# A change to a kernel

A Trainium2 kernel in raw Bass. Each change is traced through the code before it is run; then its result is given, and at the end why.

## The inputs

From the reference program:

~~~python
kernel_name = 'mk_gnn_preln_d2_gnn_r8_32d1f5'
~~~

The reference program's inputs, by name, type and shape:

~~~text
x: float32 [12500, 128]
src: int32 [200000]
dst: int32 [200000]
edge_type_4: int32 [200000]
edge_weight: float32 [200000]
L0_gnn_W1: float32 [4, 128, 128]
L0_gnn_root1: float32 [128, 128]
L0_gnn_b1: float32 [128]
L0_gnn_W2: float32 [4, 128, 128]
L0_gnn_root2: float32 [128, 128]
L0_gnn_b2: float32 [128]
L1_gnn_W: float32 [128, 128]
L1_gnn_b: float32 [128]
~~~

## The kernel

This version passes the check below. Parts that the changes do not touch are left out, as marked.

~~~python
import concourse.bass as bass
from concourse import mybir
from contextlib import ExitStack
P = 128
CG = 4
UG = 4
UC = CG * UG
RING = 4
NSLOT = RING * UC
W = 48
# ... lines 11 to 16 stand in the diff
    fp32, bf16, i32 = mybir.dt.float32, mybir.dt.bfloat16, mybir.dt.int32
    ALU, ACT, AX = mybir.AluOpType, mybir.ActivationFunctionType, mybir.AxisListType.X
    REDUCE_MAX = bass.bass_isa.ReduceOp.max
    N, D = x.shape
    E = src.shape[0]
    R = W1.shape[0]
    RD = R * D
    NT = -(-N // P)
    last_rows = N - (NT - 1) * P
    ACC = max(NT * P, N + W)
    C = -(-E // P)
    tail_edges = E - (C - 1) * P
    NG = -(-C // CG)
    NU = -(-NG // UG)
    NI = -(-NU // RING)
    last_units = NU - (NI - 1) * RING
    last_chunks = C - (NU - 1) * UC
    CT = -(-C // P)
    MB = -(-CT // 4)
# ... lines 36 to 41 stand in the diff
    LIST_LOADS = (CT > 1) + (rest > 0) + 1 + (tail_edges < P)
    assert NT % BT == 0 and RING == XR
    assert D == P and RD == 512 and NU == NT and NT % 2 == 0 and last_units == 2 and NI > 4
    assert NG <= 512 and MB >= 4 and CT > 1 and NSLOT <= P and NG > (NU - 1) * UG + 2
    table0 = nc.dram_tensor("table0", (N, D), fp32, kind="Internal").ap()
    table1 = nc.dram_tensor("table1", (NT * P, RD), fp32, kind="Internal").ap()
    table2 = nc.dram_tensor("table2", (NT * P, 2 * D), fp32, kind="Internal").ap()
    gathered = (table0, table1.rearrange("n (r d) -> (n r) d", d=D), table2.rearrange("n (a d) -> (n a) d", d=D))
    ctx = ExitStack()
    with ctx:
        def sb(name, shape, dt=fp32):
            return ctx.enter_context(nc.sbuf_tensor(name, shape, dt))
        def sem(name):
            return ctx.enter_context(nc.semaphore(name))
        acc = sb("acc", [P, ACC])
        src_col, code_col = sb("src_col", [P, C], i32), sb("code_col", [P, C], i32)
        key_col, rel, key0 = sb("key_col", [P, C]), sb("rel", [P, C]), sb("key0", [P, C])
        type_col = sb("type_col", [P, C], bf16)
        w_col, sw_col = sb("w_col", [P, C]), sb("sw_col", [P, C])
        base_f = sb("base_f", [P, NG])
        base_i = sb("base_i", [1, NG], i32)
# ... lines 63 to 68 stand in the diff
        gwindow = win[:, 0:RD]
        lists = [win[:, a * CT * P:(a + 1) * CT * P] for a in range(4)]
        sums = sb("sums", [P, 2, UG, RW])
        x_rows = sb("x_rows", [P, XR, D])
        h_rows = sb("h_rows", [P, XR, D])
        hT = sb("hT", [P, 2, P])
        tile_T = sb("tile_T", [P, 2, P])
        st = sb("st", [P, 2, RD])
        gagg = st[:, 0, :]
        first_f = st[:, 1, 0:P]
        W1s, W2s = sb("W1s", [P, R, D]), sb("W2s", [P, R, D])
        W3s, W3T = sb("W3s", [P, D]), sb("W3T", [P, D])
        root1s, root2s = sb("root1s", [P, D]), sb("root2s", [P, D])
        b1s, b2s = sb("b1s", [P, 1]), sb("b2s", [P, 1])
        b3z, b3row = sb("b3z", [P, D]), sb("b3row", [P, D])
        ident = sb("ident", [P, P])
        zeros = sb("zeros", [P, P])
        row0 = sb("row0", [P, P])
        iota = sb("iota", [P, RD])
        eps = sb("eps", [P, 1])
        stats = sb("stats", [P, 2, BT, 6])
        mv = sb("mv", [P, 2, BT, 2])
        std, rstd, shift = (sb(n, [P, 2, BT]) for n in ("std", "rstd", "shift"))
        ext, extg = sb("ext", [P, 5]), sb("extg", [P, 5])
        extm, extb = sb("extm", [5, 1]), sb("extb", [5, P])
        wscale = sb("wscale", [P, 1])
        small = sb("small", [1, 4])
        flag = sb("flag", [1, 1], i32)
        gtmp = sb("gtmp", [P, 6])
        bank = [ctx.enter_context(nc.psum_tensor(f"bank{k}", [P, 512], fp32)) for k in range(8)]
        list_ps, first_ps, base_ps, w3_ps, ext_ps, extg_ps = bank[4:8], bank[3], bank[0], bank[5], bank[6], bank[7]
        half_ps, mix_ps, wide_ps, own0_ps, turn_ps = bank[0:4], bank[4], bank[5], bank[6], bank[7]
        own_ps = turn_ps[:, P:2 * P]
        agg_ps, fin_ps, end_ps = bank[0:4], bank[4:6], bank[7]
        HC = UC // 2
        iota_ps = bank[6][:, 0:W]
        match_ps = bank[6][:, 64:64 + HC * W].rearrange("p (c w) -> p c w", w=W)
        s_first, s_first_f, s_first_t = sem("s_first"), sem("s_first_f"), sem("s_first_t")
        s_list = [sem(f"s_list{k}") for k in range(4)]
        s_weights = sem("s_weights")
        s_const, s_const_d = sem("s_const"), sem("s_const_d")
        s_cast_a, s_cast_d = sem("s_cast_a"), sem("s_cast_d")
        s_turned = sem("s_turned")
        s_copied_d, s_copied_a = sem("s_copied_d"), sem("s_copied_a")
        s_base, s_base_c = sem("s_base"), sem("s_base_c")
        s_ext, s_ext_t, s_ext_b, s_extg = sem("s_ext"), sem("s_ext_t"), sem("s_ext_b"), sem("s_extg")
        s_flag = sem("s_flag")
        s_w3, s_w3c = sem("s_w3"), sem("s_w3c")
        s_clear = sem("s_clear")
        s_step = sem("s_step")
        s_hold = sem("s_hold")
# ... lines 120 to 125 stand in the diff
        s_hturn, s_hT, s_own0, s_own0_add = (sem(n) for n in ("s_hturn", "s_hT", "s_own0", "s_own0_add"))
        s_prep, s_fin, s_fin_a, s_fin_d = (sem(n) for n in ("s_prep", "s_fin", "s_fin_a", "s_fin_d"))
        s_own, s_own_sb, s_zero = sem("s_own"), sem("s_own_sb"), sem("s_zero")
        s_load = [sem(f"s_load{k}") for k in range(2)]
        s_hload = [sem(f"s_hload{k}") for k in range(2)]
        s_x, s_tabled = [sem(f"s_x{b}") for b in range(NB)], [sem("s_tabled_a"), sem("s_tabled_b")]
        s_stored = [sem("s_stored0"), sem("s_stored1")]
        s_gidx, s_grow = sem("s_gidx"), sem("s_grow")
        s_gs, s_gwindow, s_gagg, s_gagg_sb, s_gmix, s_gacc = (
            sem(n) for n in ("s_gs", "s_gwindow", "s_gagg", "s_gagg_sb", "s_gmix", "s_gacc"))
        def wait(eng, s, v):
            if isinstance(v, int) and v <= 0:
                return
            eng.wait_ge(s, v)
        def hold(eng, at=None):
            if not isinstance(at, int):
                eng.sem_inc(s_hold)
        def first(b, n):
            return isinstance(b, int) and b < n
        def units(unit, first_unit=0):
            for u in range(first_unit, NU):
                unit(u // RING, u % RING)
        def fours(eng, tile):
            for v in range(XR):
                tile(v, v, 0)
            with eng.Fori(1, NT // XR) as i:
                for v in range(XR):
                    tile(i * XR + v, v, i)
            for v in range(NT % XR):
                tile(NT // XR * XR + v, v, NT // XR)
        def groups_of(u):
            return range(UG) if not isinstance(u, int) else range(min(UG, NG - u * UG))
        def chunks_of(u):
            return UC if not isinstance(u, int) else min(UC, C - u * UC)
        def group_chunks(u, q):
            return CG if not isinstance(u, int) else min(CG, C - (u * UG + q) * CG)
        def columns(t, n=1):
            return acc[:, bass.ds(t * P, n * P)]
        def row_base(r, slot):
            v, k = divmod(slot, UC)
            last = v < last_units - 1 or (v == last_units - 1 and k < last_chunks)
            return 16 * r * (NI - 1 + last)
        def pairs_of(s):
            return len(range(s, NT // 2, 2))
        def stored_by(r, s, n):
            return 16 * ((0, NT // 2, NT // 2 + pairs_of(s))[r] + n)
        def loaded_by(t, n):
# ... lines 173 to 178 stand in the diff
            return half_ps[t - (NT - 2)] if isinstance(t, int) and t >= NT - 2 else wide_ps
        def block(b):
            return acc[:, b * BT * P:(b + 1) * BT * P].rearrange("p (t d) -> p t d", d=D)
        def block_parts(b):
            if b < NB - 1:
                return [(0, BT, P)]
# ... lines 185 to 192 left out
        def _(eng):
            first_edges = src[0:P * P].rearrange("(p e) -> p e", e=P)
            eng.dma_start(first_f.bitcast(i32), first_edges).then_inc(s_first, 16)
            def load_block(b):
                for lo, hi, n in block_parts(b):
                    eng.dma_start(block(b)[0:n, lo:hi, :],
                                  x[(b * BT + lo) * P:(b * BT + hi - 1) * P + n, :].rearrange("(t p) d -> p t d", p=n)
# ... lines 200 to 202 left out
            for a, arr in ((1, src), (2, dst), (0, etype), (3, weight)):
                to = lists[a] if arr is weight else lists[a].bitcast(i32)
                eng.dma_start(to[:, 0:full].rearrange("p (t e) -> p t e", e=P),
                              arr[0:full * P].rearrange("(t p e) -> p t e", p=P, e=P)).then_inc(s_list[a], 16)
                if rest:
                    eng.dma_start(to[0:rest, full:full + P],
                                  arr[full * P:(C - 1) * P].rearrange("(p e) -> p e", e=P)).then_inc(s_list[a], 16)
                eng.dma_start(to[rest:rest + 1, full:full + tail_edges],
                              arr[(C - 1) * P:E].rearrange("(p e) -> p e", p=1)).then_inc(s_list[a], 16)
                if tail_edges < P:
                    eng.dma_start(to[rest:rest + 1, full + tail_edges:full + P],
                                  arr[E - (P - tail_edges):E].rearrange("(p e) -> p e", p=1)).then_inc(s_list[a], 16)
# ... lines 215 to 218 left out
            def load_pair(to, fr, t, signal):
                s = t % XR
                if t < NT - 2:
                    eng.dma_start(to[:, s:s + 2, :], fr[t * P:(t + 2) * P, :].rearrange("(a p) d -> p a d", p=P)
                                  ).then_inc(signal[s // 2], 16)
                else:
                    for k in range(2):
                        n = tile_rows(t + k)
                        eng.dma_start(to[0:n, s + k, :], fr[(t + k) * P:(t + k) * P + n, :]).then_inc(signal[s // 2], 16)
            for t in range(0, XR, 2):
                load_pair(x_rows, x, t, s_load)
            eng.wait_ge(s_const_d, N_CONST_D)
            weights = ((W1s[:, :, :], W1.rearrange("r f o -> f r o")), (root1s[:, :], root1),
                       (b1s[:, :], b1.rearrange("(p a) -> p a", a=1)), (W3s[:, :], W3),
                       (b3z[0:1, :], b3.rearrange("(p a) -> p a", p=1)),
                       (W2s[:, :, :], W2.rearrange("r f o -> f r o")), (root2s[:, :], root2),
                       (b2s[:, :], b2.rearrange("(p a) -> p a", a=1)))
# ... lines 236 to 241 stand in the diff
                    eng.dma_start(table0[(b * BT + lo) * P:(b * BT + hi - 1) * P + n, :].rearrange("(t p) d -> p t d", p=n),
                                  block(b)[0:n, lo:hi, :]).then_inc(s_tabled[b >= ZB], 16)
            for k in range(2):
# ... lines 245 to 258 stand in the diff
                eng.dma_start(table2[t * P:(t + 2) * P, :].rearrange("(a p) d -> p a d", p=P),
                              st[:, s, :].rearrange("p (a d) -> p a d", a=2)).then_inc(s_stored[s], 16)
            def load_x2(t):
# ... lines 262 to 273 stand in the diff
                    eng.dma_start(out[t * P:(t + 2) * P, :].rearrange("(a p) d -> p a d", p=P),
                                  st[:, s, 0:2 * D].rearrange("p (a d) -> p a d", a=2)).then_inc(s_stored[s], 16)
                else:
                    for k in range(2):
                        n = tile_rows(t + k)
                        eng.wait_ge(s_fin_d, t + k + (NT + 1))
# ... lines 280 to 285 stand in the diff
        def _(eng):
            eng.memset(ident[:, :], 0.0).then_inc(s_const, 1)
            eng.wait_ge(s_const, 1)
            eng.affine_select(out=ident[:, :], in_=ident[:, :], compare_op=ALU.not_equal, fill=1.0,
                              base=0, pattern=[[-1, P]], channel_multiplier=1).then_inc(s_const, 1)
            eng.iota(iota[:, :], [[1, RD]], base=0, channel_multiplier=0,
                     allow_small_or_imprecise_dtypes=True).then_inc(s_const, 1)
            eng.iota(first_node[:, :], [[P, NU], [0, UG]], base=0, channel_multiplier=0,
                     allow_small_or_imprecise_dtypes=True).then_inc(s_const, 1)
            def gather(table, slot, signal):
                eng.indirect_dma_start(
                    out=rows[:, slot, :], out_offset=None, in_=table[:, :],
                    in_offset=bass.IndirectOffsetOnAxis(ap=idx[:, slot:slot + 1], axis=0)).then_inc(signal, 16)
            def gather_unit(table, r, i, v):
# ... lines 300 to 306 stand in the diff
            narrow = eng.value_load(flag[0:1, 0:1], min_val=0, max_val=1)
            def table_ready(r):
                if r == 0:
                    for k in range(2):
                        eng.wait_ge(s_tabled[k], TABLED[k])
                else:
                    for s in ((1, 0) if r == 1 else (0, 1)):
                        eng.wait_ge(s_stored[s], stored_by(r, s, 0))
            def fast(r):
                table_ready(r)
                units(lambda i, v: gather_unit(gathered[r], r, i, v), first_unit=0 if r else RING)
            def general(r):
                table_ready(r)
                with eng.Fori(0, C) as c:
                    eng.wait_ge(s_gidx, c + (r * C + 1))
                    hold(eng)
                    gather(gathered[r], 0, s_grow)
            with eng.If(narrow == 1):
                for r in range(3):
                    fast(r)
            with eng.Else():
                for k in range(NSLOT):
                    eng.wait_ge(s_row[k], 16)
                eng.sem_inc(s_clear)
                for r in range(3):
                    general(r)
        @program.scalar
        def _(eng):
# ... lines 335 to 337 left out
            def normalise(out_rows, in_rows, p, k):
                n = out_rows.shape[0]
                return eng.activation(out_rows, in_rows, ACT.Relu, bias=shift[0:n, p, k:k + 1], scale=rstd[0:n, p, k:k + 1])
            def table_rows(b, last):
                if b < last:
                    root_of_var(b + 1, (b + 1) % 2, BT)
                eng.wait_ge(s_shift, b + 1)
                for lo, hi, n in block_parts(b):
                    for t in range(lo, hi):
                        a = block(b)[0:n, t, :]
                        ins = normalise(a, a, b % 2, t)
                ins.then_inc(s_tab, 1)
# ... lines 350 to 355 left out
            part = lists[0][0:C - full, full:full + P]
            eng.activation(part, part.bitcast(i32), ACT.Copy).then_inc(s_cast_a, 1)
# ... lines 358 to 374 left out
            eng.wait_ge(s_flag, 1)
            narrow = eng.value_load(flag[0:1, 0:1], min_val=0, max_val=1)
            def own_turned(t, s):
                eng.wait_ge(s_hturn, t + 1)
# ... lines 379 to 387 left out
            def wide_out(t, s, n):
                eng.wait_ge(s_fin, t + 1)
                wait(eng, s_stored[s], n * 16)
                eng.activation(st[:, s, :], wide_of(t)[:, :], ACT.Copy).then_inc(s_fin_a, 1)
            def own_out(t):
                eng.wait_ge(s_own, t + 1)
# ... lines 394 to 398 left out
            def finish1(t, v, n, events):
# ... lines 400 to 402 left out
                eng.wait_ge(s_stored[v // 2], n * 16 + stored_by(1, 0, 0))
                normalise(st[:, v // 2, s * 2 * D:s * 2 * D + D], fin_of(t, s)[:, 0:D], s, 0).then_inc(s_fin_a, 1)
            def finish1_last(events):
# ... lines 406 to 409 left out
                eng.wait_ge(s_stored[h], t // XR * 16 + stored_by(1, 0, 0))
                for k in range(2):
                    normalise(st[:, h, k * 2 * D:k * 2 * D + D], fin_of(t + k, k)[:, 0:D], 0, k).then_inc(s_fin_a, 1)
            def first_round():
                def sums_out(u, v, h, w):
                    eng.wait_ge(s_half, u * 2 + (h + 1))
                    wait(eng, s_mix, u - 1)
                    eng.activation(sums[:, v % 2, 2 * h:2 * h + w, :].rearrange("p g w -> p (g w)"),
                                   half_ps[v % 2 * 2 + h][:, 0:w * RW], ACT.Copy).then_inc(s_sums, 1)
                def unit(i, v):
                    u = i * RING + v
                    for q in range(UG):
# ... lines 422 to 431 left out
                        if n:
                            eng.wait_ge(s_shift, NB + g + 1)
                            for k in range(n):
                                slot = rows[:, v * UC + q * CG + k, :]
                                ins = normalise(slot, slot, p, k)
                            ins.then_inc(s_norm, 1)
# ... lines 438 to 450 left out
                eng.wait_ge(s_own, NT - 2)
# ... lines 452 to 457 left out
            def fast(r):
                def unit(i, v):
# ... lines 460 to 462 left out
                    if not first(u, 1):
                        eng.wait_ge(s_acc, u * UG + (r * NG + UG) if not isinstance(u, int) else r * NG + min(u * UG + UG, NG))
# ... lines 465 to 469 left out
            def general(r):
                if r == 0:
                    clear_early()
                    with eng.Fori(0, C) as c:
                        with eng.Fori(0, NT) as v:
                            event = c * NT + v + 1
                            eng.wait_ge(s_gagg, event)
                            eng.activation(gagg, agg_ps[0][:, :], ACT.Copy).then_inc(s_gagg_sb, 1)
                eng.wait_ge(s_gacc, (r + 1) * C * NT)
                def tile(t, v, i):
                    s = v % 2
                    if r == 0:
                        own_turned(t, s)
                        eng.wait_ge(s_own0_add, t + 1)
                    prep(r, t, s)
                    if r == 0:
                        finish0(t, s, i * 2 + v // 2)
                    elif r == 1:
                        finish1(t, v, i, NB)
                fours(eng, tile)
# ... lines 490 to 497 left out
        def _(eng):
# ... lines 499 to 505 left out
            for n in range(4 * MB):
                a, t4 = TURNS[n // MB], n % MB
                if n == 3 * MB:
                    eng.wait_ge(s_const_d, N_CONST_D)
                    eng.wait_ge(s_copied_d, 2 * MB)
                    eng.matmul(base_ps[:, 0:NG], row0[:, :], key_col[:, 0:C:CG], start=True, stop=True).then_inc(s_base, 1)
# ... lines 512 to 515 left out
                for t in range(4 * t4, min(4 * t4 + 4, CT)):
                    k = min(P, C - t * P)
                    ins = eng.transpose(list_ps[n % 4][:, (t % 4) * P:(t % 4) * P + k], lists[a][0:k, t * P:(t + 1) * P],
                                        ident[0:k, 0:k])
                ins.then_inc(s_turned, 1)
# ... lines 521 to 527 left out
            eng.matmul(w3_ps[:, P:P + D], row0[:, :], b3z[:, :], start=True, stop=True).then_inc(s_w3, 1)
            eng.wait_ge(s_base_c, 1)
            eng.wait_ge(s_w3c, 1)
            eng.wait_ge(s_flag, 1)
            narrow = eng.value_load(flag[0:1, 0:1], min_val=0, max_val=1)
            def mix(rhs, w):
                for k in range(R):
                    ins = eng.matmul(mix_ps[:, 0:w], W1s[:, k, :], rhs(k), start=(k == 0), stop=(k == R - 1))
                return ins
            def own_turn(i, t, slot):
                eng.wait_ge(s_hload[slot // 2], loaded_by(t, i))
                wait(eng, s_own_sb, t - 2)
                eng.transpose(turn_ps[:, 0:P], h_rows[:, slot, :], ident[:, :]).then_inc(s_hturn, 1)
            def own0(t, s):
                eng.wait_ge(s_hT, t + 1)
                wait(eng, s_own0_add, t)
                eng.matmul(own0_ps[:, 0:P], root1s[:, :], hT[:, s, :], start=True, stop=True).then_inc(s_own0, 1)
            def wide_in(t, s):
                eng.wait_ge(s_prep, t + 1)
                if not isinstance(t, int) or t < NT - 2:
                    wait(eng, s_fin_a, t)
                eng.matmul(wide_of(t)[:, :], tile_T[:, s, :], W2s[:, :, :].rearrange("p r d -> p (r d)"),
                           start=True, stop=True).then_inc(s_fin, 1)
            def own_in(t, s, x_slot):
                wait(eng, s_own_sb, t)
                eng.matmul(own_ps, root2s[:, :], tile_T[:, s, :], start=True, stop=False)
                eng.matmul(own_ps, x_rows[:, x_slot, :], ident[:, :], start=False, stop=True).then_inc(s_own, 1)
            def finish0(t, s, x_slot):
                wide_in(t, s)
                own_in(t, s, x_slot)
            def finish(r, t, s):
                eng.wait_ge(s_prep, t + (r * NT + 1))
                if r == 1 and first(t, 2):
                    eng.wait_ge(s_fin_a, NT)
                    eng.wait_ge(s_acc, NG)
                elif r == 1:
                    eng.wait_ge(s_fin_a, t + (NT - 1))
                elif first(t, 2):
                    eng.wait_ge(s_fin_a, 2 * NT)
                wait(eng, s_fin_d, t + ((r - 1) * NT - 1))
                if r == 1:
# ... lines 569 to 574 stand in the diff
                    wait(eng, s_acc, u * UG)
                    mix(lambda k: sums[:, v % 2, 0:w, k * W:(k + 1) * W], w * W).then_inc(s_mix, 1)
                def unit(i, v):
                    u = i * RING + v
                    for q in range(UG):
                        h = q // 2
                        if q in groups_of(u):
                            n = group_chunks(u, q)
                            g = u * UG + q
                            eng.wait_ge(s_wide, g + 1)
                            if q % 2 == 0:
                                wait(eng, s_sums, u * 2 + (h - 3))
# ... lines 587 to 596 stand in the diff
                        if q == 1:
                            own_turn(i, u, v)
                            if not first(u, 1):
                                mix_unit(u - 1, v - 1, UG)
                    own0(u, v % 2)
                    if u == NU - 1:
                        mix_unit(u, v, NG - u * UG)
                    if not first(u, 2):
                        finish0(u - 2, v % 2, (v - 2) % XR)
# ... lines 606 to 608 left out
                for t in range(NT - 2, NT):
                    own_in(t, t % 2, t % XR)
            def fast(r):
                def unit(i, v):
                    u = i * RING + v
                    eng.wait_ge(s_window, u * 2 + ((r - 1) * 2 * NU + 2))
                    if not first(u, RING) or r > 1:
                        eng.wait_ge(s_acc, u * UG + (r * NG - (RING - 1) * UG) if not first(u, RING) else r * NG)
# ... lines 617 to 625 stand in the diff
                        if q == 1 and not first(u, 2):
                            finish(r, u - 2, v % 2)
                if r == 1:
                    eng.wait_ge(s_sums, 2 * NU)
                    eng.wait_ge(s_fin_a, NT)
                units(unit)
                for t in range(NT - 2, NT):
                    finish(r, t, t % 2)
            def general(r):
                with eng.Fori(0, C) as c:
                    eng.wait_ge(s_grow, c * 16 + (r * C * 16 + 16))
                    hold(eng)
                    with eng.Fori(0, NT) as v:
                        event = c * NT + v + (r * C * NT + 1)
                        eng.wait_ge(s_gwindow, event)
                        if r == 0:
                            eng.matmul(agg_ps[0][:, :], rows[:, 0, :], gwindow, start=True, stop=True).then_inc(s_gagg, 1)
                            eng.wait_ge(s_gagg_sb, event)
                            mix(lambda k: gagg[:, k * P:(k + 1) * P], P).then_inc(s_gmix, 1)
                        else:
                            eng.matmul(mix_ps[:, 0:P], rows[:, 0, :], gwindow[:, 0:P], start=True, stop=True).then_inc(s_gmix, 1)
                def tile(t, v, i):
                    if r == 0:
                        own_turn(i, t, v)
                        own0(t, v % 2)
                        finish0(t, v % 2, v)
                    else:
                        finish(r, t, v % 2)
                eng.wait_ge(s_gacc, (r + 1) * C * NT)
                fours(eng, tile)
            with eng.If(narrow == 1):
# ... lines 657 to 659 left out
            with eng.Else():
                for r in range(3):
                    general(r)
        @program.vector
        def _(eng):
            steps = [0]
            def link(ins):
                steps[0] += 1
                ins.then_inc(s_step, 1)
                eng.wait_ge(s_step, steps[0])
            eng.wait_ge(s_first, 16)
            eng.tensor_copy(first_f, first_f.bitcast(i32)).then_inc(s_first_f, 1)
# ... lines 672 to 677 left out
            for u in range(RING):
                eng.tensor_copy(idx[:, u * UC:(u + 1) * UC], first_ps[:, u * UC:(u + 1) * UC]).then_inc(s_idx, 1)
            def mean_and_var(e, p, sources):
                hold(eng, e)
                for k, rows_k in enumerate(sources):
                    ins = eng.bn_stats(stats[0:rows_k.shape[0], p, k, :], rows_k)
                ins.then_inc(s_stats, 1)
                eng.wait_ge(s_stats, e + 1)
                hold(eng, e)
                for k, rows_k in enumerate(sources):
                    n = rows_k.shape[0]
                    ins = eng.bn_aggr(mv[0:n, p, k, :], stats[0:n, p, k, :])
                ins.then_inc(s_mv, 1)
            def scale_and_shift(e, p, n):
# ... lines 692 to 694 left out
                eng.scalar_tensor_tensor(out=shift[:, p, 0:n], in0=mv[:, p, 0:n, 0], scalar=-1.0, in1=rstd[:, p, 0:n],
                                         op0=ALU.mult, op1=ALU.mult).then_inc(s_shift, 1)
# ... lines 697 to 703 left out
            for a in (1, 2):
                eng.wait_ge(s_list[a], 16 * LIST_LOADS)
                eng.tensor_copy(lists[a][:, 0:full], lists[a][:, 0:full].bitcast(i32))
                part = lists[a][0:C - full, full:full + P]
                eng.tensor_copy(part, part.bitcast(i32)).then_inc(s_cast_d, 1)
            scale_and_shift(EARLY - 1, (EARLY - 1) % 2, BT)
            for a, to in ((1, src_col), (2, key_col)):
                for t in range(MB):
# ... lines 712 to 714 left out
                    eng.tensor_copy(to[:, t * 512:t * 512 + w], list_ps[n % 4][:, 0:w]).then_inc(s_copied_d, 1)
# ... lines 716 to 736 left out
            link(eng.tensor_scalar(ext[:, 1:4:2], ext[:, 1:4:2], -1.0, None, ALU.mult))
            eng.sem_inc(s_ext)
            link(eng.scalar_tensor_tensor(out=key0[:, :], in0=type_col[:, :], scalar=float(W), in1=rel[:, :],
                                          op0=ALU.mult, op1=ALU.add))
# ... lines 741 to 749 left out
            link(eng.tensor_tensor(wscale[:, :], extg[:, 2:3], extg[:, 3:4], ALU.add))
            link(eng.tensor_scalar(wscale[:, :], wscale[:, :], RANGE_EPS, None, ALU.add))
            link(eng.reciprocal(wscale[:, :], wscale[:, :]))
            link(eng.tensor_scalar(sw_col[:, :], w_col[:, :], extg[:, 3:4], wscale[:, 0:1], ALU.add, ALU.mult))
            link(eng.tensor_scalar(small[:, 0:1], extg[0:1, 0:1], float(W), None, ALU.is_lt))
            link(eng.tensor_scalar(small[:, 1:2], extg[0:1, 1:2], 0.0, None, ALU.is_le))
            link(eng.tensor_scalar(small[:, 3:4], extg[0:1, 4:5], float(P), None, ALU.is_le))
            link(eng.tensor_tensor(small[:, 2:3], small[:, 0:1], small[:, 1:2], ALU.mult))
            link(eng.tensor_tensor(small[:, 2:3], small[:, 2:3], small[:, 3:4], ALU.mult))
            eng.tensor_copy(flag[:, :], small[:, 2:3]).then_inc(s_flag, 1)
# ... lines 760 to 765 left out
            eng.tensor_copy(W3T[:, :], w3_ps[:, 0:P])
            eng.tensor_copy(b3row[:, :], w3_ps[:, P:P + D]).then_inc(s_w3c, 1)
            def clear_rest():
                eng.wait_ge(s_tabled[1], TABLED[1])
                eng.memset(acc[:, ZB * BT * P:ACC], 0.0).then_inc(s_zero, 1)
            eng.wait_ge(s_flag, 1)
            narrow = eng.value_load(flag[0:1, 0:1], min_val=0, max_val=1)
# ... lines 773 to 778 stand in the diff
                    skip_runtime_bounds_check_because="the lists name nodes of the graph alone")[1]
            def add(r, g, base, sums_ps):
                a = acc[:, bass.ds(base, W)]
                wait(eng, s_acc, g + r * NG)
                eng.tensor_tensor(a, a, sums_ps, ALU.add).then_inc(s_acc, 1)
            def add_own0(t):
                a = columns(t)
                eng.wait_ge(s_own0, t + 1)
                eng.tensor_tensor(a, a, own0_ps[:, 0:P], ALU.add).then_inc(s_own0_add, 1)
            def finish1(t, v, n, events):
                s = v % 2
                eng.wait_ge(s_fin, t + (NT + 1))
                mean_and_var(t + events, s, [fin_of(t, s)[:, 0:D]])
                eng.wait_ge(s_stored[v // 2], n * 16 + stored_by(1, 0, 0))
                eng.tensor_tensor(st[:, v // 2, s * 2 * D + D:s * 2 * D + 2 * D], fin_of(t, s)[:, 0:D], b3row[:, :], ALU.add).then_inc(s_fin_d, 1)
                eng.tensor_copy(columns(t), zeros[:, :]).then_inc(s_zero, 1)
                scale_and_shift(t + events, s, 1)
            def finish1_last(events):
# ... lines 797 to 799 left out
                mean_and_var(t + events, 0, [fin_of(t + k, k)[:, 0:D] for k in range(2)])
                eng.wait_ge(s_stored[h], t // XR * 16 + stored_by(1, 0, 0))
                for k in range(2):
                    eng.tensor_tensor(st[:, h, k * 2 * D + D:k * 2 * D + 2 * D], fin_of(t + k, k)[:, 0:D], b3row[:, :],
                                      ALU.add).then_inc(s_fin_d, 1)
# ... lines 805 to 807 left out
            def finish2(t, v, n):
                h, s = v // 2, v % 2
                eng.wait_ge(s_fin, t + (2 * NT + 1))
                eng.wait_ge(s_stored[h], n * 16 + stored_by(2, h, 0))
                eng.wait_ge(s_load[h], n * 16 + (x_loads(h) + 16))
                eng.tensor_tensor(st[:, h, s * D:(s + 1) * D], fin_of(t, s)[:, 0:D], x_rows[:, v, :], ALU.add).then_inc(s_fin_d, 1)
# ... lines 814 to 822 left out
            def take_idx(code, c, v, n, r=0):
                table_rows(idx[:, v * UC:v * UC + n], code[:, bass.ds(c, n)], r).then_inc(s_idx, 1)
            def first_round():
# ... lines 826 to 834 left out
                def unit(i, v):
                    u = i * RING + v
                    for q in range(UG):
# ... lines 838 to 840 left out
                        if raw:
                            for k in range(n):
                                eng.wait_ge(s_row[v * UC + q * CG + k], 16)
                            mean_and_var(NB + g, p, [rows[:, v * UC + q * CG + k, :] for k in range(n)])
                        if n:
                            if q == 0 and not first(u, 2):
                                eng.wait_ge(s_half, u * 2 - 2)
                            for k in range(n):
                                c = u * UC + (q * CG + k)
                                ins = eng.tensor_scalar(wide[:, v % 2, q * CG + k, :], iota[:, 0:RW], key0[:, bass.ds(c, 1)],
                                                        sw_col[:, bass.ds(c, 1)], ALU.is_equal, ALU.mult)
                            ins.then_inc(s_wide, 1)
                            if raw:
                                scale_and_shift(NB + g, p, n)
                        if q == 1 and not first(u, 1) and (not isinstance(u, int) or u + RING - 1 < NU):
                            eng.wait_ge(s_half, u * 2)
# ... lines 857 to 868 left out
            def fast(r):
                code, wt = (code_col, sw_col) if r < 2 else (src_col, w_col)
                def weigh(c, v, h, n, u):
                    lo, n = h * HC, min(HC, n - h * HC)
                    slots = window[:, v * UC + lo:v * UC + lo + n, :]
                    part = u * 2 + ((r - 1) * 2 * NU + h + 1)
                    wait(eng, s_window, part - 1)
# ... lines 876 to 878 left out
                    eng.wait_ge(s_eq, part)
                    eng.tensor_tensor(slots, match_ps[:, 0:n, :],
                                      wt[:, bass.ds(c + lo, n)].unsqueeze(2).to_broadcast([P, n, W]),
                                      ALU.mult).then_inc(s_window, 1)
                if r == 1:
                    eng.wait_ge(s_half, 2 * NU)
# ... lines 885 to 892 left out
                def unit(i, v):
# ... lines 894 to 900 left out
                    eng.wait_ge(s_agg, u + ((r - 1) * NU + 1))
# ... lines 902 to 918 left out
            def general(r):
# ... lines 920 to 927 left out
                with eng.Fori(0, C) as c:
                    start, at, wt, ty, ok, key = (gtmp[:, k:k + 1] for k in range(6))
                    done = c * (NT * per + pre) + (0, C * (NT * 8 + 3), C * (NT * 10 + 6))[r]
                    table_rows(idx[:, 0:1], code[:, bass.ds(c, 1)], r).then_inc(s_gidx, 1)
                    eng.memset(start, 0.0).then_inc(s_gs, 1)
                    eng.tensor_copy(wt, weights[:, bass.ds(c, 1)]).then_inc(s_gs, 1)
                    eng.tensor_scalar(ty, type_col[:, bass.ds(c, 1)], float(P), 1.0, ALU.mult, ALU.add).then_inc(s_gs, 1)
                    with eng.Fori(0, NT) as v:
                        event = c * NT + v + (r * C * NT + 1)
                        so_far = done + v * per + pre
                        eng.wait_ge(s_gs, so_far)
                        eng.tensor_tensor(at, key_col[:, bass.ds(c, 1)], start, ALU.subtract).then_inc(s_gs, 1)
                        if r == 0:
                            eng.wait_ge(s_gs, so_far + 1)
                            eng.tensor_scalar(ok, at, 0.0, None, ALU.is_ge).then_inc(s_gs, 1)
                            eng.tensor_scalar(key, at, float(P), None, ALU.is_lt).then_inc(s_gs, 1)
                            eng.wait_ge(s_gs, so_far + 3)
                            eng.tensor_tensor(ok, ok, key, ALU.mult).then_inc(s_gs, 1)
                            eng.tensor_tensor(at, at, ty, ALU.add).then_inc(s_gs, 1)
                            eng.wait_ge(s_gs, so_far + 5)
                            eng.tensor_tensor(at, at, ok, ALU.mult).then_inc(s_gs, 1)
                            eng.wait_ge(s_gs, so_far + 6)
                            eng.tensor_scalar(at, at, -1.0, None, ALU.add).then_inc(s_gs, 1)
                        eng.wait_ge(s_gs, so_far + (per - 1))
                        width = RD if r == 0 else P
                        eng.tensor_scalar(gwindow[:, 0:width], iota[:, 0:width], at, wt,
                                          ALU.is_equal, ALU.mult).then_inc(s_gwindow, 1)
                        eng.tensor_scalar(start, start, float(P), None, ALU.add).then_inc(s_gs, 1)
                        a = columns(v)
                        eng.wait_ge(s_gmix, event)
                        eng.tensor_tensor(a, a, mix_ps[:, 0:P], ALU.add).then_inc(s_gacc, 1)
# ... lines 959 to 994 left out
~~~

## The check

Each version is built for the chip and then run in the instruction-level simulator with its race detector on. The run must end, and the outputs must be finite and agree with the reference within bounds. A version can fail by a data race, a semaphore race, a deadlock, NaN or inf, wrong values, a read of memory that it has not written, or a refusal by the build. The simulator fills memory that was never written with NaN and refuses most reads of bytes that still belong to an earlier tile.

## Change 1, to the kernel above

~~~diff
--- before.py
+++ after.py
@@ -11,6 +11,7 @@
 XR = 4
 BT = 7
 EARLY = 6
+OB = 8
 LN_EPS = 1e-5
 RANGE_EPS = 1e-8
 def build(nc, x, src, dst, etype, weight, W1, root1, b1, W2, root2, b2, W3, b3, out):
@@ -36,6 +37,7 @@
     RW = R * W
     NB = NT // BT
     RAW = RING * UG
+    NO = NU // RING
     WIN = max(2 * UC * RW, 4 * CT * P)
     full = (CT - 1) * P
     rest = C - full - 1
@@ -63,6 +65,8 @@
         first_node = sb("first_node", [P, NU * UG])
         idx = sb("idx", [P, NSLOT], i32)
         rows = sb("rows", [P, NSLOT, D])
+        spare = sb("spare", [P, D])
+        single_src, single_code = sb("single_src", [NO, P], i32), sb("single_code", [NO, P], i32)
         win = sb("win", [P, WIN])
         wide = win[:, 0:2 * UC * RW].rearrange("p (a c w) -> p a c w", a=2, w=RW)
         window = win[:, 0:NSLOT * W].rearrange("p (s w) -> p s w", w=W)
@@ -120,6 +124,9 @@
         s_idx, s_eq, s_window = sem("s_idx"), sem("s_eq"), sem("s_window")
         s_row = [sem(f"s_row{k}") for k in range(NSLOT)]
         s_agg, s_acc = sem("s_agg"), sem("s_acc")
+        s_single = [[sem(f"s_single{r}{b}") for b in range(2)] for r in range(3)]
+        s_single_code = sem("s_single_code")
+        s_single_list = sem("s_single_list")
         s_stats, s_mv, s_std, s_rstd, s_shift, s_norm, s_tab = (
             sem(n) for n in ("s_stats", "s_mv", "s_std", "s_rstd", "s_shift", "s_norm", "s_tab"))
         s_wide, s_half, s_sums, s_mix = (sem(n) for n in ("s_wide", "s_half", "s_sums", "s_mix"))
@@ -173,6 +180,12 @@
             return 16 * (n + 1 + (isinstance(t, int) and t >= NT - 2))
         def x_loads(s):
             return 16 * (pairs_of(s) + ((NT // 2 - 1) % 2 == s))
+        def is_single(r, u, k=UC - 1):
+            return k == UC - 1 and u % RING == RING - 1 and (r > 0 or u >= RING)
+        def single_number(r, j):
+            return r * NO + j - 1
+        def single_buffer(n):
+            return rows[:, NSLOT - 1, :] if n % 2 == 0 else spare[:, :]
         def fin_of(t, s):
             return end_ps if isinstance(t, int) and t == NT - 1 else fin_ps[s]
         def wide_of(t):
@@ -236,6 +249,10 @@
             assert len(weights) == N_WEIGHTS
             for to, fr in weights:
                 eng.dma_start(to, fr).then_inc(s_weights, 16)
+            last = NO * RING * UC * P
+            for to, arr in ((single_src, src), (single_code, etype)):
+                eng.dma_start(to[:, :], arr[0:last].rearrange("(j c e) -> j c e", c=RING * UC, e=P)[:, RING * UC - 1, :]
+                              ).then_inc(s_single_list, 16)
             for b in range(NB):
                 eng.wait_ge(s_tab, b + 1)
                 for lo, hi, n in block_parts(b):
@@ -245,14 +262,18 @@
                 eng.wait_ge(s_tabled[k], TABLED[k])
             for t in range(0, XR, 2):
                 load_pair(h_rows, table0, t, s_hload)
-            for t in range(NT):
+            eng.wait_ge(s_flag, 1)
+            narrow = eng.value_load(flag[0:1, 0:1], min_val=0, max_val=1)
+            def table1_out(t):
                 eng.wait_ge(s_fin_a, t + 1)
                 eng.dma_start(table1[t * P:(t + 1) * P, :], st[:, t % 2, :]).then_inc(s_stored[t % 2], 16)
-                if t % 2 == 1 and t - 1 + XR < NT:
-                    eng.wait_ge(s_own, t + 1)
-                    load_pair(x_rows, x, t - 1 + XR, s_load)
-                    load_pair(h_rows, table0, t - 1 + XR, s_hload)
-            for t in range(0, NT, 2):
+            def next_h(t):
+                eng.wait_ge(s_hturn, t + 1)
+                load_pair(h_rows, table0, t - 1 + XR, s_hload)
+            def next_x(t):
+                eng.wait_ge(s_own, t + 1)
+                load_pair(x_rows, x, t - 1 + XR, s_load)
+            def table2_out(t):
                 s = t // 2 % 2
                 eng.wait_ge(s_fin_a, t + (NT + 2))
                 eng.wait_ge(s_fin_d, t + 2)
@@ -262,12 +283,15 @@
                 s = t % XR
                 eng.dma_start(x_rows[:, s:s + 2, :], table2[t * P:(t + 2) * P, D:2 * D].rearrange("(a p) d -> p a d", p=P)
                               ).then_inc(s_load[s // 2], 16)
-            for s in range(2):
-                eng.wait_ge(s_stored[s], stored_by(2, s, 0))
-            eng.wait_ge(s_own, NT)
-            for t in range(0, XR, 2):
-                load_x2(t)
-            for t in range(0, NT, 2):
+            def first_x2():
+                table_stored(2)
+                eng.wait_ge(s_own, NT)
+                for t in range(0, XR, 2):
+                    load_x2(t)
+            def table_stored(r):
+                for s in range(2):
+                    eng.wait_ge(s_stored[s], stored_by(r, s, 0))
+            def out_pair(t):
                 s = t // 2 % 2
                 if t < NT - 2:
                     eng.wait_ge(s_fin_d, t + (NT + 2))
@@ -280,6 +304,81 @@
                         eng.dma_start(out[(t + k) * P:(t + k) * P + n, :], st[0:n, s, k * D:(k + 1) * D]).then_inc(s_stored[s], 16)
                 if t + XR < NT:
                     load_x2(t + XR)
+            def single_rows(r, j, lo, hi):
+                n = single_number(r, j)
+                if lo == 0:
+                    if n == 0:
+                        eng.wait_ge(s_half, 2 * RING)
+                        eng.wait_ge(s_single_list, 32)
+                    elif n > 1:
+                        r0, j0 = divmod(n - 1, NO)
+                        u = j0 * RING + RING - 1
+                        if r0 == 0:
+                            eng.wait_ge(s_half, 2 * u + 2)
+                        else:
+                            eng.wait_ge(s_agg, (r0 - 1) * NU + u + 1)
+                    if r == 1 and j == 0:
+                        eng.wait_ge(s_single_code, 1)
+                numbers, table = (single_src, single_code, single_src)[r], (table0, gathered[1], table2)[r]
+                for p in range(lo, hi, OB):
+                    found = nc.values_load_multi_w_load_instructions(
+                        numbers[j:j + 1, p:p + OB], engines=(mybir.EngineType.SP,), min_val=0, max_val=table.shape[0] - 1,
+                        skip_runtime_bounds_check_because="the lists name nodes of the graph alone")[1]
+                    for k in range(OB):
+                        eng.dma_start(single_buffer(n)[p + k:p + k + 1, :], table[bass.ds(found[k], 1), 0:D]
+                                      ).then_inc(s_single[r][n % 2], 16)
+            def singles(r, u):
+                if u < 2:
+                    if r > 0:
+                        single_rows(r, 0, u * P // 2, (u + 1) * P // 2)
+                else:
+                    j, part = divmod(u + 2, RING)
+                    if j < NO:
+                        single_rows(r, j, part * P // RING, (part + 1) * P // RING)
+            def fast0():
+                for u in range(NU):
+                    if u % 2 == 0 and 2 <= u < NT - 2:
+                        next_h(u - 1)
+                    if u > 2:
+                        table1_out(u - 3)
+                        if u % 2 == 0 and u < NT:
+                            next_x(u - 3)
+                    singles(0, u)
+                for t in range(NT - 3, NT):
+                    table1_out(t)
+            def fast1():
+                table_stored(1)
+                for u in range(NU):
+                    if u % 2 == 0 and u > 2:
+                        table2_out(u - 4)
+                    singles(1, u)
+                for t in range(NT - 4, NT, 2):
+                    table2_out(t)
+            def fast2():
+                first_x2()
+                for u in range(NU):
+                    if u % 2 == 0 and u > 2:
+                        out_pair(u - 4)
+                    singles(2, u)
+                for t in range(NT - 4, NT, 2):
+                    out_pair(t)
+            def general():
+                for t in range(NT):
+                    table1_out(t)
+                    if t % 2 == 1 and t - 1 + XR < NT:
+                        next_x(t)
+                        next_h(t)
+                for t in range(0, NT, 2):
+                    table2_out(t)
+                first_x2()
+                for t in range(0, NT, 2):
+                    out_pair(t)
+            with eng.If(narrow == 1):
+                fast0()
+                fast1()
+                fast2()
+            with eng.Else():
+                general()
             for s in range(2):
                 eng.wait_ge(s_stored[s], stored_by(2, s, x_loads(s) // 16))
         @program.gpsimd
@@ -300,7 +399,8 @@
                 u = i * RING + v
                 eng.wait_ge(s_idx, u + (r * NU + 1))
                 for k in range(chunks_of(u)):
-                    gather(table, v * UC + k, s_row[v * UC + k])
+                    if not is_single(r, u, k):
+                        gather(table, v * UC + k, s_row[v * UC + k])
             for v in range(RING):
                 gather_unit(x, 0, 0, v)
             eng.wait_ge(s_flag, 1)
@@ -569,6 +669,16 @@
                     eng.transpose(fin_of(t, s)[:, 0:D], tile_T[:, s, :], ident[:, :]).then_inc(s_fin, 1)
                 else:
                     eng.matmul(fin_of(t, s)[:, 0:D], tile_T[:, s, :], W3T[:, :], start=True, stop=True).then_inc(s_fin, 1)
+            def chunk_rows(r, u, k):
+                slot = u % RING * UC + k
+                if is_single(r, u, k):
+                    n = single_number(r, u // RING)
+                    so_far = len(range(n, single_number(r, 0 if r else 1) - 1, -2))
+                    eng.wait_ge(s_single[r][n % 2], 16 * P * so_far)
+                    return single_buffer(n)
+                if r > 0 or u >= RING:
+                    eng.wait_ge(s_row[slot], u // RING * 16 + (row_base(r, slot) + 16))
+                return rows[:, slot, :]
             def first_round():
                 def mix_unit(u, v, w):
                     eng.wait_ge(s_sums, u * 2 + 2)
@@ -587,10 +697,7 @@
                             if first(u, RING):
                                 eng.wait_ge(s_norm, g + 1)
                             for k in range(n):
-                                if not first(u, RING):
-                                    slot = v * UC + q * CG + k
-                                    eng.wait_ge(s_row[slot], i * 16 + (row_base(0, slot) + 16))
-                                ins = eng.matmul(half_ps[v % 2 * 2 + h][:, q % 2 * RW:(q % 2 + 1) * RW], rows[:, v * UC + q * CG + k, :],
+                                ins = eng.matmul(half_ps[v % 2 * 2 + h][:, q % 2 * RW:(q % 2 + 1) * RW], chunk_rows(0, u, q * CG + k),
                                                  wide[:, v % 2, q * CG + k, :], start=(k == 0), stop=(k == n - 1))
                             if q % 2 == 1 or q == groups_of(u)[-1]:
                                 ins.then_inc(s_half, 1)
@@ -617,9 +724,7 @@
                     for q in groups_of(u):
                         n = group_chunks(u, q)
                         for k in range(n):
-                            slot = v * UC + q * CG + k
-                            eng.wait_ge(s_row[slot], i * 16 + (row_base(r, slot) + 16))
-                            ins = eng.matmul(agg_ps[v][:, q * W:(q + 1) * W], rows[:, slot, :], window[:, slot, :],
+                            ins = eng.matmul(agg_ps[v][:, q * W:(q + 1) * W], chunk_rows(r, u, q * CG + k), window[:, v * UC + q * CG + k, :],
                                              start=(k == 0), stop=(k == n - 1))
                         if q == groups_of(u)[-1]:
                             ins.then_inc(s_agg, 1)
@@ -773,6 +878,9 @@
             def codes():
                 link(eng.scalar_tensor_tensor(out=code_col[:, :], in0=src_col[:, :], scalar=float(R), in1=type_col[:, :],
                                               op0=ALU.mult, op1=ALU.add))
+                eng.wait_ge(s_single_list, 32)
+                eng.scalar_tensor_tensor(out=single_code[:, :], in0=single_src[:, :], scalar=float(R), in1=single_code[:, :],
+                                         op0=ALU.mult, op1=ALU.add).then_inc(s_single_code, 1)
             def bases(u, n):
                 return nc.values_load_multi_w_load_instructions(
                     base_i[0:1, bass.ds(u * UG, n)], engines=(mybir.EngineType.DVE,), min_val=0, max_val=N - 1,
~~~

### Trace

1. Hunks in order.
 - OB = 8 and NO = NU // RING are added.
 - New SBUF: spare [P, D], single_src and single_code [NO, P] i32.
 - New semaphores: s_single[3][2], s_single_code, s_single_list.
 - Helpers: is_single, single_number, single_buffer.
 - SP: two list loads; a flag read; the straight store/load loops become functions; single_rows issues row-by-row DMAs; fast0, fast1, fast2 and general sit under an If.
 - Pool: the gather of slot 63 is skipped for single chunks.
 - PE: chunk_rows picks wait and buffer in both matmul loops.
 - Vector: codes() also forms single_code.

2. Sizes. The asserts ask NT % 7 == 0, NT even, last_units == 2, NG <= 512 and MB >= 4 (so C > 1536). NU is then 98 or 126. Hand runs use NU = NT = 98: NI = 25, NO = 24. New SBUF is 512 + 512 + 512 = 1536 bytes per partition. The printed tiles sum to roughly 190 KB, against the roughly 208 KiB that the Trainium skill's SBUF page calls usable, so space is not close.

3. Do the lists hold the right edges? `last` = 24·4·16·128 = 196608, below E, since C > 97·16 = 1552 means E exceeds it. Row j is chunk 64j + 63, edges e = 0..127. Unit u = 4j + 3, k = 15 is chunk 16u + 15 = 64j + 63. src_col holds, after the transposes, edge e of a chunk on partition e, and the new DMA writes partition p + k from number p + k. The pairing agrees with weights and keys.

4. Row numbers per round. r = 0 indexes table0 by src. r = 1 indexes the (n r) view of table1 by src·4 + type, formed in Vector fp32 and below 2^24, hence exact. r = 2 takes table2[src, 0:D], the first half of each row, where finish1 puts the normalised data. Maximum values match the shapes. single_src and single_code are written by DMA under `s_single_list`; Vector waits 32 before reading and overwriting, SP waits 32 at n == 0, and SP waits `s_single_code` 1 at r = 1, j = 0. All reads follow their writers. The call to codes() is not printed; the passing round 1 needs code_col from it.

5. Buffer reuse. Numbers: r = 0, j = 1..23 give n = 0..22; r = 1 gives 23..46; r = 2 gives 47..70. Even n uses rows slot 63, odd uses spare. n = 0 waits s_half >= 8, so unit 3 has read slot 63, and its earlier gather, statistics and normalise lie behind that through s_norm. n = 1 is spare's first use. n = 2: divmod(1, 24) = (0, 1), u = 7, s_half >= 16, the reader of n = 0. n = 24: divmod(23, 24) = (0, 23), u = 95, s_half >= 192, the reader of n = 22. n = 25: (1, 0), u = 3, s_agg >= 4, reader of 23. n = 49: (2, 0), s_agg >= 102. Each wait covers number n - 2 exactly. Could the increment precede the read? It rides the unit's last matmul, and matmuls complete in program order by the Trainium skill's TensorE page.

6. Completion counts. Each single is 128 DMAs of 16, so 2048. so_far for r = 0: n = 0 gives 1, n = 2 gives 2, n = 22 gives 12. For r = 1 the start is 23: n = 23 and 24 give 1, n = 46 gives 12. The largest wait is 24576. Could early increments of number n + 2 satisfy the wait for n? They share s_single[r][n % 2], but n + 2 is issued only after n's matmul ends, so the wait needs all 128 DMAs, as the Trainium skill's DMA page demands of full counts. No ambiguity.

7. Removed gathers. Slot 63 is used only at v = 3; the raw one at u = 3 stays since is_single needs u >= RING. The other slots keep `u // RING * 16 + row_base + 16`. For r = 0, u < 4 there is still no s_row wait, with s_norm before it. In the last units 96 and 97, slots 0..31 only. The general branch waits s_row[k] >= 16 once, still met. idx column 63 is written and simply not read.

8. Round 0 loads. next_h(u - 1) for u = 2..94 loads t = 4..96; next_x(u - 3) for u = 4..96 loads t = 4..96; table1_out covers 0..94, then 95..97. The h reload now waits s_hturn rather than s_own. Does anything else read h_rows? The printed reader is own_turn's transpose, which increments s_hturn; turn t + 1 covers both slots. x keeps s_own. Successive loads on one semaphore remain separated by the consumer.

9. Deadlock in round 0. SP at u = 2 issues the load of h 4 first, then waits s_half >= 8. Unit 3 on PE needs finish0(1), whose wide_in needs s_fin_a >= 1, and no table1 store; wide_out(2) is the first that needs one, and its matmul is in unit 4. Unit 7 needs the j = 1 rows, issued at u = 2..5; the last blocking store there, table1_out(2), needs finish0(2) from unit 4. In general j ends at SP step 4j + 1, needing table1_out(4j - 2), finished in unit 4j, before unit 4j + 3. The reuse wait at step 4j - 2 names unit 4j - 5. No cycle.

10. Rounds 1 and 2. table_stored orders all table1 or table2 stores before SP reads. j = 0 is issued at u = 0, 1, j = 1 at u = 2..5. SP step 4 runs table2_out(0), needing finish(1, 1) from unit 3, which needs only j = 0. Unit 7 follows. Step 8 needs finish(1, 5) from unit 7, whose rows are issued. table2_out covers 0..92, then 94, 96. out_pair does the same, and load_x2(t + 4) still follows the s_fin_d wait that frees x_rows. first_x2 waits s_own NT. Round 2's finish2 for t takes rows loaded at SP step t, ahead of unit t + 2.

11. Flag and legality on SP. SP waits s_flag before value_load; the flag chain on Vector needs the lists, which SP issued earlier. DMAs with register row offsets in DRAM on SP, no cast, static SBUF partition, are plain HWDGE copies. Register reuse by eight values resembles Vector's bases; how the builder frees registers is not shown. Each DMA reads its registers on the sequencer that loads them, before the next load of eight. Vector's operands all start at partition 0, so no quadrant clash.

12. Forecast. The riskiest new access is the DMA overwrite of slot 63 or spare; `eng.wait_ge(s_agg, (r0 - 1) * NU + u + 1)` and its s_half counterpart close it, and the s_single wait closes the read. What remains is register pressure over OB = 8 and unseen lines. A pass is expected.

Verdict before the run: it passes the check (chance of passing: 80 in 100).

### Result

The version failed with a data race.

~~~text
RaceCondition: Single-core race (core 0)
READ(x_rows) without proper synchronization with prior op WRITE(x_rows) that updates s_load0 to 32, but this READ only waited on s_load0 >= 16. The prior op is SDMA packets on HWDGE queue of SP (qSPDynamicHW) engines 0,1,2,3,4,5,6,7,8,9,10,11,12,13,14,15 (#129 on engine 0).
Prior Instruction I-609 :  SP DMACopy wait:S[s_own]>=2 out=[dt.float32@x_rows_set:[[512, 128], [128, 2], [1, 128]]] in=[dt.float32@in_x_dram_set+65536:[[128, 128], [16384, 2], [1, 128]]] queue=qSPDynamicHW mode=Copy oob_is_err=True cce_op=AluOpType.bypass single_packet=False ant_dge_precooked=True  update:S[s_load0]+=16
Current Instruction I-84554 :  PE Matmult out=[dt.float32@bank7_set+128:[[512, 128], [1, 128]]] in=[dt.float32@ident_set:[[128, 128], [1, 128]], dt.float32@x_rows_set:[[512, 128], [1, 128]]] start_tensor_calc=False stop_tensor_calc=True tile_size=(128, 128) tile_position=(0, 0)  update:S[s_own]++1
~~~

## Trying a fix

PE reads x_rows in `own_in` with no wait on `s_load`; the message's write is the load of tiles 4 and 5 (offset 65536 = 4 * 128 * 128, behind s_own >= 2), which brings s_load0 to 32, while the reader is covered only to 16. Before the change SP issued x and then h of a pair, so the `s_hload` wait in `own_turn`, an ordered increment behind x's writes on each engine, covered x too. `fast0` issues `next_h` two steps before `next_x`, so h's count says nothing about x. A repair can make PE wait for x itself. Swapping the loads back would undo the early h reload. Both fast callers need it: `finish0(u - 2, ...)` and the closing `own_in` loop. `general` still loads x before h.

~~~diff
--- before.py
+++ after.py
@@ -710,4 +710,5 @@
                         mix_unit(u, v, NG - u * UG)
                     if not first(u, 2):
+                        eng.wait_ge(s_load[(u - 2) % XR // 2], loaded_by(u - 2, (u - 2) // XR))
                         finish0(u - 2, v % 2, (v - 2) % XR)
                 units(unit)
@@ -715,4 +716,5 @@
                     wide_in(t, t % 2)
                 for t in range(NT - 2, NT):
+                    eng.wait_ge(s_load[t % XR // 2], loaded_by(t, t // XR))
                     own_in(t, t % 2, t % XR)
             def fast(r):
~~~

Tile 4 now waits s_load0 >= 32. For NT = 98, tiles 96 and 97 wait 16 * 26, which counts both DMAs of the split last pair. Each next load on a semaphore follows `s_own`, hence the wait before it, so counts stay unambiguous. SP loads pair u after `own_in(u - 3)` from unit u - 1, and PE needs it in unit u + 2 or in the closing loop, so no cycle appears. The chief risk is a second fault in the single rows, hidden until now. Chance of passing: 80 in 100.

The patched version passed the check.

The pass confirms that the two waits on `s_load` close the reported race and that the single rows hide no second fault that this check finds; the patched version was not run on a chip. It is a cure: PE waits for the x rows that it reads, and the early h reload stays. Other places would do, such as inside `own_in` for integer `t`. Neither hunk was tested alone.

## Why change 1 failed

The Trainium skill's DMA page gives the rule: a completion increment lands only after every earlier write of that SDMA engine. It vouches for nothing issued later. Before the change, x then h of a pair went over the same 16 engines, so h's count covered both. A chip is exposed too: nothing makes the DMA land, or even issue, before the matmul. Stale rows on a chip: not run.

The trace in hindsight. Step 8 went wrong. It saw that the h reload "now waits s_hturn rather than s_own", that "x keeps s_own", and that "Successive loads on one semaphore remain separated by the consumer". Those waits protect the old rows from being overwritten; whether the new x rows had arrived before `own_in` was never asked. Running SP steps 2, 4 and 6 against PE units 4, 6 and 8 would have shown x tile 4 issued after h tile 6, with no later h wait before its read in unit 6.

Step 12 named the overwrite of slot 63 or spare as the riskiest access; the x load, now issued after h, was riskier. The slot and semaphore counts in steps 3, 5, 6 and 7 recount correctly.

To carry over. When a change reorders DMA issues on a queue, check that every reader of each load still waits for a completion that covers it: the load's own, or that of a DMA still issued later on the same engines. A reader may have relied on the semaphore of a DMA that used to be issued later and is now issued earlier. Check arrival separately from the wait that frees the buffer.
